# A change to a kernel

A Trainium2 kernel in Tile. Each change is traced through the code before it is run; then its result is given, and at the end why.

## The inputs

From the reference program:

~~~python
kernel_name = 'mk_conv_attn_hybrid_d2_conv_nchw256_a6ef21'
~~~

The reference program's inputs, by name, type and shape:

~~~text
x: float32 [4, 256, 64, 64]
L0_conv_Wq: float32 [256, 256]
L0_conv_bq: float32 [256]
L0_conv_Wk: float32 [256, 256]
L0_conv_bk: float32 [256]
L0_conv_Wv: float32 [256, 256]
L0_conv_bv: float32 [256]
L0_conv_Wo: float32 [256, 256]
L0_conv_bo: float32 [256]
L1_attn_Wp: float32 [128, 256]
L1_attn_bp: float32 [128]
L1_attn_Wg: float32 [1, 128]
L1_ffn_router_w: float32 [8, 256]
L1_ffn_w1: float32 [8, 256, 256]
L1_ffn_b1: float32 [8, 256]
L1_ffn_w2: float32 [8, 256, 256]
L1_ffn_b2: float32 [8, 256]
~~~

## The kernel

This version passes the check below.

~~~python
from contextlib import ExitStack
import concourse.bass as bass
import concourse.tile as tile
from concourse import mybir
from concourse.masks import make_identity
from concourse._compat import with_exitstack
FP = mybir.dt.float32
AF = mybir.ActivationFunctionType
ALU = mybir.AluOpType
AX = mybir.AxisListType
PSUM = bass.MemoryType.PSUM
P = 128
NEG = -1.0e30
def steps(*gens):
    for g in gens:
        yield from g
@with_exitstack
def hybrid_block_kernel(ctx: ExitStack, tc: tile.TileContext, ins: dict, out: bass.AP):
    nc = tc.nc
    x = ins["x"]
    B, C, HW = x.shape
    W = 64
    NC = C // P
    TB = 512
    NT = TB // P
    NBI = HW // TB
    NB = B * NBI
    E = ins["w1b"].shape[0]
    WIN = 64
    GRP = C // 32
    SCALE = float(C) ** -0.5
    EPS = 1e-5
    XBUFS = 3
    TBUFS = 4
    XW = TB + 2 * W
    AHEAD = NBI
    FETCH = 2
    I32, U32 = mybir.dt.int32, mybir.dt.uint32
    ENG = mybir.EngineType
    GROUPS = (*[2] * 13, *[1] * 6)
    assert sum(GROUPS) == NB
    first_of = [sum(GROUPS[:k]) for k in range(len(GROUPS))]
    where = [(k, j) for k, n in enumerate(GROUPS) for j in range(n)]
    U = 2
    UP = U * P
    slots_of = [2 * n * TB // UP for n in GROUPS]
    slots_of[0] -= E - 1
    slots_of[-1] += 2 * (E - 1)
    assert slots_of[0] > 0
    first_slot = [sum(slots_of[:k]) for k in range(len(GROUPS) + 1)]
    SLOTS = max(slots_of)
    N = B * HW
    ROOM = N + UP
    RW = C + 2 * E
    IN_RANGE = "a slot's expert and row are computed on the chip from counts of a known sum"
    const = ctx.enter_context(tc.tile_pool(name="const", bufs=1))
    xsp = ctx.enter_context(tc.tile_pool(name="xsp", bufs=3))
    xp = ctx.enter_context(tc.tile_pool(name="xp", bufs=XBUFS))
    xtp = ctx.enter_context(tc.tile_pool(name="xtp", bufs=TBUFS))
    vp = ctx.enter_context(tc.tile_pool(name="vp", bufs=3))
    w1p = ctx.enter_context(tc.tile_pool(name="w1p", bufs=1))
    w2p = ctx.enter_context(tc.tile_pool(name="w2p", bufs=2))
    w3p = ctx.enter_context(tc.tile_pool(name="w3p", bufs=3))
    w4p = ctx.enter_context(tc.tile_pool(name="w4p", bufs=4))
    rowp = ctx.enter_context(tc.tile_pool(name="rowp", bufs=7))
    w1sp = ctx.enter_context(tc.tile_pool(name="w1sp", bufs=3))
    hbm = ctx.enter_context(tc.tile_pool(name="hbm", bufs=1, space=bass.MemoryType.DRAM))
    ps_a = ctx.enter_context(tc.tile_pool(name="ps_a", bufs=5, space=PSUM))
    ps_s = ctx.enter_context(tc.tile_pool(name="ps_s", bufs=3, space=PSUM))
    xt, xT = {}, {}
    def load_x(g):
        if g >= NB:
            return
        b, i = divmod(g, NBI)
        t = xp.tile([P, NC, XW], FP, tag="x", name=f"x_{g}")
        lo, hi = max(0, i * TB - W), min(HW, i * TB + TB + W)
        at = lo - (i * TB - W)
        nc.sync.dma_start(
            t[:, :, at : at + hi - lo], x[b, :, lo:hi].rearrange("(c p) n -> p c n", p=P)
        )
        xt[g] = t
    def load_xT(g):
        if g >= NB:
            return
        b, i = divmod(g, NBI)
        t = xtp.tile([P, NT, C], FP, tag="xT", name=f"xT_{g}")
        nc.sync.dma_start(
            t, ins["xT"][b, i * TB : (i + 1) * TB, :].rearrange("(t p) c -> p t c", p=P)
        )
        xT[g] = t
    xs_of, stats = {}, {}
    def load_xs(g):
        if g >= NB:
            return
        b, i = divmod(g, NBI)
        pool, tag = (xtp, "xT") if g < NBI and g % 3 else (xsp, "xs")
        t = pool.tile([P, NC, TB], FP, tag=tag, name=f"xs_{g}")
        nc.sync.dma_start(
            t, x[b, :, i * TB : (i + 1) * TB].rearrange("(c p) n -> p c n", p=P)
        )
        xs_of[g] = t
    def channel_stats(g):
        if g >= NB:
            return
        b, i = divmod(g, NBI)
        t = xs_of.pop(g)
        if i == 0:
            stats[b] = w2p.tile([P, NC, NBI, 6], FP, tag="stats", name=f"stats_{b}")
        for c in range(NC):
            inst = nc.vector.bn_stats(stats[b][:, c, i, :], t[:, c, :])
            if b:
                tc.keep_in_program_order(inst)
    for g in range(NBI):
        load_xs(g)
        channel_stats(g)
    for g in range(XBUFS):
        load_x(g)
    def load_const(name, shape, src):
        t = const.tile(shape, FP, tag=name, name=name)
        nc.scalar.dma_start(t, src)
        return t
    def proj_w(*names):
        t = w2p.tile([P, len(names), NC, C], FP, tag="xc", name=names[0])
        for n, name in enumerate(names):
            nc.scalar.dma_start(t[:, n], ins[name].rearrange("(c p) o -> p c o", p=P))
        return (t[:, n] for n in range(len(names)))
    wqT, wkT = proj_w("WqT", "WkT")
    wvT, wo = proj_w("WvT", "Wo")
    bq, bk, bv = (load_const(n, [P, NC], ins[n]) for n in ("bq", "bk", "bv"))
    outb = const.tile([P, C], FP, tag="outb", name="outb")
    nc.scalar.dma_start(outb, ins["bo"].partition_broadcast(P))
    A = ins["WpT"].shape[1]
    wpr = const.tile([P, NC, A + E], FP, tag="wpr", name="wpr")
    nc.scalar.dma_start(wpr[:, :, 0:A], ins["WpT"].rearrange("(c p) a -> p c a", p=P))
    nc.scalar.dma_start(wpr[:, :, A:], ins["rwT"].rearrange("(c p) e -> p c e", p=P))
    bp = load_const("bp", [P, A], ins["bp"].partition_broadcast(P))
    wg = load_const("wg", [P, A], ins["wg"].partition_broadcast(P))
    F1 = NC * C
    w1b = const.tile([P, E, F1 + NC], FP, tag="w1b", name="w1b")
    w2 = const.tile([P, E, NC, C], FP, tag="w2", name="w2")
    b2b = const.tile([P, E, C], FP, tag="b2b", name="b2b")
    def load_experts():
        nc.sync.dma_start(w1b, ins["w1b"].rearrange("e p n -> p e n"))
        for e in range(E):
            nc.sync.dma_start(w2[:, e], ins["w2"][e].rearrange("(c p) f -> p c f", p=P))
        nc.sync.dma_start(b2b, ins["b2"].partition_broadcast(P))
    ident = const.tile([P, P], FP, tag="ident", name="ident")
    make_identity(nc, ident)
    nhalf = const.tile([P, 4], FP, tag="nhalf", name="nhalf")
    nc.gpsimd.memset(nhalf, -0.5)
    gavg = const.tile([P, P], FP, tag="gavg", name="gavg")
    nc.gpsimd.memset(gavg, 1.0 / GRP)
    gview = gavg.rearrange("p (j k) -> p j k", k=GRP)
    nc.gpsimd.affine_select(
        out=gview, in_=gview, compare_op=ALU.is_ge, fill=0.0,
        base=0, pattern=[[-GRP, P // GRP], [0, GRP]], channel_multiplier=1,
    )
    nc.gpsimd.affine_select(
        out=gview, in_=gview, compare_op=ALU.is_ge, fill=0.0,
        base=GRP - 1, pattern=[[GRP, P // GRP], [0, GRP]], channel_multiplier=-1,
    )
    NK = 4 * W
    mask = const.tile([P, NK], FP, tag="mask", name="mask")
    nc.gpsimd.memset(mask, NEG)
    pads = const.tile([P, 3], FP, tag="pads", name="pads")
    nc.gpsimd.memset(pads, NEG)
    for r in range(2):
        part = mask[r * W : (r + 1) * W]
        near = part[:, r * W : (r + 3) * W].rearrange("p (a w) -> p a w", w=W)
        nc.gpsimd.memset(near, 0.0)
        for sign in (1, -1):
            nc.gpsimd.affine_select(
                out=near, in_=near, compare_op=ALU.is_ge, fill=NEG,
                base=1, pattern=[[0, 3], [-sign, W]], channel_multiplier=sign,
            )
        for edge in (0, W - 1):
            nc.gpsimd.affine_select(
                out=pads[r * W : (r + 1) * W], in_=pads[r * W : (r + 1) * W],
                compare_op=ALU.not_equal, fill=0.0,
                base=-edge, pattern=[[0, 3]], channel_multiplier=1,
            )
    logits = []
    for n in range(4):
        t = const.tile([P, NK + 3], FP, tag=f"logits_{n}", name=f"logits_{n}")
        nc.gpsimd.tensor_copy(t[:, NK:], pads)
        logits.append(t)
    band = const.tile([P, P], FP, tag="band", name="band")
    nc.gpsimd.memset(band, 1.0)
    nc.gpsimd.affine_select(
        out=band, in_=band, compare_op=ALU.is_ge, fill=0.0,
        base=0, pattern=[[1, P]], channel_multiplier=-1,
    )
    nc.gpsimd.affine_select(
        out=band, in_=band, compare_op=ALU.is_ge, fill=0.0,
        base=WIN - 1, pattern=[[-1, P]], channel_multiplier=1,
    )
    bandl = const.tile([P, WIN], FP, tag="bandl", name="bandl")
    nc.gpsimd.memset(bandl, 1.0)
    nc.gpsimd.affine_select(
        out=bandl[0:WIN], in_=bandl[0:WIN], compare_op=ALU.is_ge, fill=0.0,
        base=0, pattern=[[1, WIN]], channel_multiplier=-1,
    )
    nc.gpsimd.affine_select(
        out=bandl[WIN:P], in_=bandl[WIN:P], compare_op=ALU.is_ge, fill=0.0,
        base=-1, pattern=[[-1, WIN]], channel_multiplier=1,
    )
    before_ = const.tile([P, P], FP, tag="before", name="before")
    nc.gpsimd.memset(before_, 1.0)
    nc.gpsimd.affine_select(
        out=before_, in_=before_, compare_op=ALU.is_gt, fill=0.0,
        base=0, pattern=[[1, P]], channel_multiplier=-1,
    )
    ones = const.tile([P, P], FP, tag="ones", name="ones")
    nc.gpsimd.memset(ones, 1.0)
    def iota(name, shape, pattern, base=0, by_partition=0):
        t = const.tile(shape, FP, tag=name, name=name)
        nc.gpsimd.iota(
            t, pattern=pattern, base=base, channel_multiplier=by_partition,
            allow_small_or_imprecise_dtypes=True,
        )
        return t
    favour = iota("favour", [P, NT, E], [[0, NT], [-1, E]], base=E)
    region = iota("region", [P, E], [[ROOM, E]])
    place = iota("place", [P, NT], [[P, NT]], by_partition=1)
    upto = const.tile([1, E, E], FP, tag="upto", name="upto")
    nc.gpsimd.memset(upto, 1.0)
    nc.gpsimd.affine_select(
        out=upto, in_=upto, compare_op=ALU.is_ge, fill=0.0,
        base=0, pattern=[[1, E], [-1, E]], channel_multiplier=0,
    )
    slot_no = iota("slot_no", [1, SLOTS], [[1, SLOTS]])
    slot_row = iota("slot_row", [1, SLOTS], [[UP, SLOTS]])
    given = const.tile([1, E], FP, tag="given", name="given")
    nc.gpsimd.memset(given, 0.0)
    base = const.tile([1, E + 1], FP, tag="base", name="base")
    nc.gpsimd.memset(base, float(E * ROOM))
    blank = const.tile([P, U, RW], FP, tag="blank", name="blank")
    nc.gpsimd.memset(blank, 0.0)
    nc.vector.tensor_scalar_add(
        blank[:, :, C + E :].bitcast(U32), place[:, 0:U].unsqueeze(2).to_broadcast([P, U, E]),
        float(N),
    )
    rows_in = hbm.tile([E * ROOM + UP, RW], FP, tag="rows_in", name="rows_in")
    def rows_at(at):
        return rows_in[bass.ds(at, UP), :].rearrange("(t p) r -> p t r", p=P)
    nc.sync.dma_start(rows_at(E * ROOM), blank)
    stored = [
        nc.sync.dma_start(
            out[N:, :].rearrange("(t p) c -> p t c", p=P), blank[:, :, 0:C]
        ).ins
    ]
    def rsqrt(out_, var, eps, n, name):
        ve = w4p.tile([P, 4], FP, tag="ve", name=f"ve_{name}")
        nc.vector.tensor_scalar_add(ve[:, :n], var, eps)
        nc.gpsimd.tensor_tensor(out_, ve[:, :n], nhalf[:, :n], ALU.pow)
    def rsqrt_v(out_, var, eps, n, name):
        def four(tag, dtype=FP):
            return w4p.tile([P, 4], dtype, tag=tag, name=f"{tag}_{name}")[:, :n]
        ve, guess, t = four("nve"), four("guess", I32), four("nt")
        nc.vector.tensor_scalar_add(ve, var, eps)
        nc.vector.tensor_single_scalar(guess, ve.bitcast(I32), 1, op=ALU.arith_shift_right)
        nc.vector.tensor_scalar(guess, guess, -1.0, float(0x5F3759DF), ALU.mult, ALU.add)
        y = guess.bitcast(FP)
        for last in (False, False, True):
            nc.vector.tensor_mul(t, y, y)
            nc.vector.scalar_tensor_tensor(t, t, -0.5, ve, ALU.mult, ALU.mult)
            new = out_ if last else y
            nc.vector.scalar_tensor_tensor(new, t, 1.5, y, ALU.add, ALU.mult)
    qk = const.tile([P, NC, C], FP, tag="qk", name="qk")
    qb = const.tile([P, NC], FP, tag="qb", name="qb")
    vo = const.tile([P, NC, C + 1], FP, tag="vo", name="vo")
    qbk = const.tile([P, 1], FP, tag="qbk", name="qbk")
    bqb = w3p.tile([P, 2, NC, P], FP, tag="xl_tok", name="bqb")
    for ci in range(NC):
        nc.gpsimd.tensor_copy(bqb[:, 0, ci, :], bq[:, ci : ci + 1].to_broadcast([P, P]))
        nc.gpsimd.tensor_copy(bqb[:, 1, ci, :], bv[:, ci : ci + 1].to_broadcast([P, P]))
    def product(dst, pairs, n, name):
        ps = ps_a.tile([P, n], FP, tag="a", name=f"pw_{name}")
        for k, (lhsT, rhs) in enumerate(pairs):
            nc.tensor.matmul(ps, lhsT, rhs, start=(k == 0), stop=(k == NC - 1))
        return ps
    for c in range(NC):
        cols = slice(c * P, (c + 1) * P)
        both = range(NC)
        ps = product(qk, [(wqT[:, o, cols], wkT[:, o, :]) for o in both], C, f"qk{c}")
        nc.scalar.mul(qk[:, c, :], ps, SCALE)
        ps = product(qb, [(wkT[:, o, cols], bq[:, o : o + 1]) for o in both], 1, f"qb{c}")
        nc.scalar.mul(qb[:, c : c + 1], ps, SCALE)
        ps = product(vo, [(wvT[:, o, cols], wo[:, o, :]) for o in both], C, f"vo{c}")
        nc.scalar.copy(vo[:, c, 0:C], ps)
        ps = product(vo, [(wqT[:, o, cols], bk[:, o : o + 1]) for o in both], 1, f"u{c}")
        nc.scalar.mul(vo[:, c, C : C + 1], ps, SCALE)
    ps = product(qbk, [(bqb[:, 0, o, :], bk[:, o : o + 1]) for o in range(NC)], 1, "qbk")
    nc.scalar.mul(qbk, ps, SCALE)
    ps = product(outb, [(bqb[:, 1, o, :], wo[:, o, :]) for o in range(NC)], C, "outb")
    nc.vector.tensor_add(outb, outb, ps)
    mean_c = const.tile([P, P], FP, tag="mean_c", name="mean_c")
    nc.gpsimd.memset(mean_c, 1.0 / C)
    ps = product(wpr, [(mean_c, wpr[:, ci, :]) for ci in range(NC)], A + E, "wpr")
    for ci in range(NC):
        nc.vector.tensor_sub(wpr[:, ci, :], wpr[:, ci, :], ps)
    norm = {}
    def image_norm(b):
        mv = w2p.tile([P, NC, 2], FP, tag="imv", name=f"imv_{b}")
        for c in range(NC):
            nc.vector.bn_aggr(mv[:, c, :], stats[b][:, c].rearrange("p i s -> p (i s)"))
        mean = w2p.tile([P, NC], FP, tag="imean", name=f"imean_{b}")
        nc.vector.tensor_copy(mean, mv[:, :, 0])
        gm = ps_a.tile([P, NC], FP, tag="a", name=f"gm_{b}")
        nc.tensor.matmul(gm, gavg, mean, start=True, stop=True)
        spread = w2p.tile([P, NC], FP, tag="ispread", name=f"ispread_{b}")
        nc.vector.tensor_sub(spread, mean, gm)
        nc.vector.tensor_mul(spread, spread, spread)
        nc.vector.tensor_add(spread, spread, mv[:, :, 1])
        gv = ps_a.tile([P, NC], FP, tag="a", name=f"gv_{b}")
        nc.tensor.matmul(gv, gavg, spread, start=True, stop=True)
        vc = w2p.tile([P, NC], FP, tag="ivc", name=f"ivc_{b}")
        nc.vector.scalar_tensor_tensor(vc, gv, EPS, mv[:, :, 1], ALU.mult, ALU.add)
        rc = w2p.tile([P, NC], FP, tag="irc", name=f"irc_{b}")
        rsqrt_v(rc, vc, EPS * EPS, NC, f"c{b}")
        norm[b] = (mean, rc)
    xn, vt, v0, qt, ct = {}, {}, {}, {}, {}
    def produce(g):
        if g >= NB:
            return
        b, i = divmod(g, NBI)
        if i == 0:
            image_norm(b)
        mean, rc = norm[b]
        t = xn[g] = xt.pop(g)
        lo = W if i == 0 else 0
        hi = XW - W if i == NBI - 1 else XW
        for c in range(NC):
            tc.keep_in_program_order(nc.vector.tensor_scalar(
                t[:, c, lo:hi], t[:, c, lo:hi], mean[:, c : c + 1], rc[:, c : c + 1],
                ALU.subtract, ALU.mult,
            ))
        if lo:
            nc.gpsimd.memset(t[:, :, 0:lo], 0.0)
        if hi < XW:
            nc.gpsimd.memset(t[:, :, hi:XW], 0.0)
        yield
        v = vp.tile([P, NT, C + 1], FP, tag="v", name=f"v_{g}")
        vt[g] = v
        if i == 0:
            v0[b] = w1p.tile([P, C + 1], FP, tag="v0", name=f"v0_{b}")
        for j in range(0 if i == 0 else 1, NT + 1):
            ps = ps_a.tile([P, C + 1], FP, tag="a", name=f"psv_{g}_{j}")
            for ci in range(NC):
                nc.tensor.matmul(
                    ps, t[:, ci, j * P : (j + 1) * P], vo[:, ci, :],
                    start=(ci == 0), stop=(ci == NC - 1),
                )
            nc.scalar.copy(v[:, j - 1, :] if j else v0[b], ps)
            if j == 2:
                yield
        yield
        first = v0[b] if i == 0 else vt[g - 1][:, NT - 1, :]
        qdotb = w2p.tile([P, NT], FP, tag="qdotb", name=f"qdotb_{g}")
        ct[g] = qdotb
        H = P // 2
        nc.scalar.activation(
            qdotb[0:H, 0:1], first[H:P, C : C + 1], AF.Identity, bias=qbk[H:P]
        )
        nc.scalar.activation(
            qdotb[0:H, 1:NT], v[H:P, 0 : NT - 1, C], AF.Identity, bias=qbk[H:P]
        )
        nc.scalar.activation(qdotb[H:P, :], v[0:H, :, C], AF.Identity, bias=qbk[0:H])
        q = w2p.tile([P, NC, TB], FP, tag="q", name=f"q_{g}")
        qt[g] = q
        for co in range(NC):
            ps = ps_a.tile([P, TB], FP, tag="a", name=f"psq_{g}_{co}")
            for ci in range(NC):
                nc.tensor.matmul(
                    ps, qk[:, ci, co * P : (co + 1) * P], t[:, ci, W : W + TB],
                    start=(ci == 0), stop=(ci == NC - 1),
                )
            nc.scalar.activation(q[:, co, :], ps, AF.Identity, bias=qb[:, co : co + 1])
            if co == NC - 1:
                tc.keep_in_program_order(nc.vector.tensor_add(
                    xT[g], xT[g], outb.unsqueeze(1).to_broadcast([P, NT, C])
                ))
            yield
    def token_norm(srcs, name, rsqrt=rsqrt):
        mv = w2p.tile([P, NT, 2], FP, tag="tmv", name=f"tmv_{name}")
        for t, src in enumerate(srcs):
            st = w4p.tile([P, 6], FP, tag="tst", name=f"tst_{name}_{t}")
            nc.vector.bn_stats(st, src)
            nc.vector.bn_aggr(mv[:, t, :], st)
        rstd = w2p.tile([P, NT], FP, tag="trstd", name=f"trstd_{name}")
        rsqrt(rstd, mv[:, :, 1], 1e-5, NT, name)
        return mv, rstd
    wxs, sums, table, norm1 = {}, {}, {}, {}
    hots, chosens, tokens = {}, {}, {}
    dispatched = {k: [] for k in range(len(GROUPS))}
    latest = []
    def paced(inst):
        if latest:
            tc.add_manual_dep(
                inst.ins, latest[-1].name,
                mybir.DependencyInfo(mybir.DependencyClass.Sync, mybir.DependencyReason.DATA),
                reason="pace of the indirect transfers",
            )
        return inst
    def attend(g):
        if g >= NB:
            return
        b, i = divmod(g, NBI)
        t_, v, q, x1T = xn.pop(g), vt[g], qt.pop(g), xT[g]
        first = v0[b] if i == 0 else vt[g - 1][:, NT - 1, :]
        def softmax(pair):
            top = w4p.tile([P, 2], FP, tag="stop", name=f"stop_{g}_{pair}")
            rows = []
            for u in range(2):
                t = pair + u
                ps = ps_a.tile([P, NK], FP, tag="a", name=f"pss_{g}_{t}")
                for ci in range(NC):
                    nc.tensor.matmul(
                        ps, q[:, ci, t * P : (t + 1) * P], t_[:, ci, t * P : t * P + NK],
                        start=(ci == 0), stop=(ci == NC - 1),
                    )
                s = logits[t]
                nc.vector.tensor_tensor_reduce(
                    out=s[:, 0:NK], in0=ps, in1=mask, scale=1.0, scalar=pads[:, 0:1],
                    op0=ALU.add, op1=ALU.max, accum_out=top[:, u : u + 1],
                )
                rows.append(s)
            qdotb = ct[g][:, pair : pair + 2]
            nc.vector.tensor_add(top, top, qdotb)
            nc.vector.tensor_sub(top, qdotb, top)
            pe = w2p.tile([P, 2, NK + 3], FP, tag="pe", name=f"pe_{g}_{pair}")
            den = w4p.tile([P, 2], FP, tag="den", name=f"den_{g}_{pair}")
            for u in range(2):
                nc.scalar.activation(
                    pe[:, u, :], rows[u], AF.Exp, bias=top[:, u : u + 1],
                    accum_out=den[:, u : u + 1],
                )
            nc.vector.reciprocal(den, den)
            return pe, den
        def apply(pair, pe, den):
            pt = ps_a.tile([P, 2, 2, P], FP, tag="a", name=f"ptp_{g}_{pair}")
            for u in range(2):
                for j in range(2):
                    nc.tensor.transpose(pt[:, u, j, :], pe[:, u, j * P : (j + 1) * P], ident)
            pT = w2p.tile([P, 2, 2, P], FP, tag="pT", name=f"pT_{g}_{pair}")
            latest.append(nc.scalar.copy(pT, pt).ins)
            yield
            ps = ps_a.tile([P, 2, C], FP, tag="a", name=f"psc_{g}_{pair}")
            for u in range(2):
                t = pair + u
                vals = (v[:, t - 1, 0:C] if t else first[:, 0:C], v[:, t, 0:C])
                for j in range(2):
                    nc.tensor.matmul(
                        ps[:, u, :], pT[:, u, j, :], vals[j], start=(j == 0), stop=(j == 1)
                    )
            for u in range(2):
                nc.vector.scalar_tensor_tensor(
                    x1T[:, pair + u, :], ps[:, u, :], den[:, u : u + 1], x1T[:, pair + u, :],
                    ALU.mult, ALU.add,
                )
            yield
        got = [softmax(0)]
        yield
        got.append(softmax(2))
        yield
        yield from apply(0, *got[0])
        yield from apply(2, *got[1])
        load_x(g + XBUFS)
        norm1[g] = token_norm([x1T[:, t, :] for t in range(NT)], f"a{g}")
    def tail(g):
        if not 0 <= g < NB:
            return
        b, i = divmod(g, NBI)
        x1T = xT.pop(g)
        xc = w2p.tile([P, NC, TB], FP, tag="xc", name=f"xc_{g}")
        for c in range(NC):
            pt = ps_a.tile([P, TB], FP, tag="a", name=f"ptx_{g}_{c}")
            for t in range(NT):
                nc.tensor.transpose(
                    pt[:, t * P : (t + 1) * P], x1T[:, t, c * P : (c + 1) * P], ident
                )
            nc.scalar.copy(xc[:, c, :], pt)
        yield
        mv, rstd = norm1.pop(g)
        pj = w2p.tile([P, NT, A], FP, tag="pj", name=f"pj_{g}")
        y8 = w2p.tile([P, NT, E], FP, tag="y8", name=f"y8_{g}")
        for pair in range(0, NT, 2):
            ps = ps_a.tile([P, 2, A + E], FP, tag="a", name=f"psp_{g}_{pair}")
            for u in range(2):
                t = pair + u
                for ci in range(NC):
                    nc.tensor.matmul(
                        ps[:, u, :], xc[:, ci, t * P : (t + 1) * P], wpr[:, ci, :],
                        start=(ci == 0), stop=(ci == NC - 1),
                    )
            for u in range(2):
                t = pair + u
                nc.vector.scalar_tensor_tensor(
                    pj[:, t, :], ps[:, u, 0:A], rstd[:, t : t + 1], bp, ALU.mult, ALU.add
                )
            nc.vector.tensor_copy(y8[:, pair : pair + 2, :], ps[:, :, A:])
            yield
        nc.scalar.activation(pj, pj, AF.Tanh)
        nc.vector.tensor_mul(pj, pj, wg.unsqueeze(1).to_broadcast([P, NT, A]))
        z = w2p.tile([P, NT], FP, tag="z", name=f"z_{g}")
        nc.vector.tensor_reduce(z, pj, AX.X, ALU.add)
        yield
        nc.scalar.activation(z, z, AF.Exp, scale=-1.0)
        yield
        wx = w2p.tile([P, NT, C + 1 + E], FP, tag="wx", name=f"wx_{g}")
        wxs[g] = wx
        nc.vector.tensor_scalar_add(z, z, 1.0)
        nc.vector.reciprocal(wx[:, :, C], z)
        gr = w2p.tile([P, NT], FP, tag="gr", name=f"gr_{g}")
        nc.vector.tensor_mul(gr, wx[:, :, C], rstd)
        for t in range(NT):
            nc.vector.tensor_scalar(
                wx[:, t, 0:C], x1T[:, t, :], mv[:, t, 0:1], gr[:, t : t + 1],
                ALU.subtract, ALU.mult,
            )
        nc.vector.tensor_mul(
            wx[:, :, C + 1 :], y8, gr.unsqueeze(2).to_broadcast([P, NT, E])
        )
        yield
        wl = w1p.tile([P, NT, C + 1 + E], FP, tag="wl", name=f"wl_{g}")
        if i == 0:
            nc.vector.memset(wl[WIN:P, 0, :], 0.0)
        else:
            nc.scalar.copy(wl[WIN:P, 0, :], wxs[g - 1][WIN:P, NT - 1, :])
        nc.scalar.copy(wl[WIN:P, 1:NT, :], wx[WIN:P, 0 : NT - 1, :])
        nc.scalar.copy(wl[0:WIN], wx[0:WIN])
        yield
        t2 = x1T
        lg = w2p.tile([P, NT, E], FP, tag="lg", name=f"lg_{g}")
        for t in range(NT):
            ps = ps_a.tile([P, C + 1 + E], FP, tag="a", name=f"psw_{g}_{t}")
            nc.tensor.matmul(ps[0:WIN], bandl, wl[:, t, :], start=True, stop=True)
            nc.tensor.matmul(ps[WIN:P], band[:, WIN:P], wx[:, t, :], start=True, stop=True)
            rden = w4p.tile([P, 1], FP, tag="rden", name=f"rden_{g}_{t}")
            nc.vector.reciprocal(rden, ps[:, C : C + 1])
            nc.vector.scalar_tensor_tensor(
                t2[:, t, :], ps[:, 0:C], rden, x1T[:, t, :], ALU.mult, ALU.add
            )
            nc.vector.scalar_tensor_tensor(
                lg[:, t, :], ps[:, C + 1 :], rden, y8[:, t, :], ALU.mult, ALU.add
            )
            if t == 1:
                yield
        mv, rstd = token_norm([t2[:, t, :] for t in range(NT)], f"f{g}", rsqrt_v)
        tok = w3p.tile([P, NT, RW], FP, tag="xl_tok", name=f"tok_{g}")
        for t in range(NT):
            nc.vector.tensor_scalar(
                tok[:, t, 0:C], t2[:, t, :], mv[:, t, 0:1], rstd[:, t : t + 1],
                ALU.subtract, ALU.mult,
            )
        scale = w2p.tile([P, 2, NT], FP, tag="scale", name=f"scale_{g}")
        nc.vector.tensor_scalar_add(scale[:, 0, :], rstd, 1.0)
        nc.vector.scalar_tensor_tensor(
            scale[:, 1, :], mv[:, :, 0], -1.0, rstd, ALU.mult, ALU.mult
        )
        for t in range(NT):
            nc.scalar.activation(
                t2[:, t, :], t2[:, t, :], AF.Identity,
                scale=scale[:, 0, t : t + 1], bias=scale[:, 1, t : t + 1],
            )
        inst = nc.sync.dma_start(
            out[g * TB : (g + 1) * TB, :].rearrange("(t p) c -> p t c", p=P), t2
        ).ins
        tc.declare_no_dep(inst, group="adds", reason="sums of other blocks' rows")
        tc.add_to_no_dep_group("stores", inst)
        stored.append(inst)
        load_xT(g + TBUFS)
        yield
        all_e = [P, NT, E]
        hot = hots[g] = w2p.tile([P, 2, NT, E], FP, tag="hot", name=f"hot_{g}")
        comb = w2p.tile([P, 2, NT], FP, tag="comb", name=f"comb_{g}")
        best = w2p.tile([P, 2, NT], FP, tag="best", name=f"best_{g}")
        for c in range(2):
            nc.vector.tensor_reduce(best[:, c, :], lg, AX.X, ALU.max)
            at = w2p.tile(all_e, FP, tag="at", name=f"at_{g}_{c}")
            nc.vector.tensor_tensor(
                at, lg, best[:, c, :].unsqueeze(2).to_broadcast(all_e), ALU.is_ge
            )
            nc.vector.tensor_mul(at, at, favour)
            first = w2p.tile([P, NT], FP, tag="first", name=f"first_{g}_{c}")
            nc.vector.tensor_reduce(first, at, AX.X, ALU.max)
            nc.vector.tensor_tensor(
                hot[:, c], at, first.unsqueeze(2).to_broadcast(all_e), ALU.is_equal
            )
            if c == 0:
                nc.vector.scalar_tensor_tensor(lg, hot[:, 0], NEG, lg, ALU.mult, ALU.add)
        diff = w2p.tile([P, NT], FP, tag="diff", name=f"diff_{g}")
        nc.vector.tensor_sub(diff, best[:, 0, :], best[:, 1, :])
        nc.vector.tensor_mul(diff, diff, rstd)
        nc.scalar.activation(diff, diff, AF.Tanh, scale=0.5)
        nc.vector.tensor_scalar(comb[:, 0, :], diff, 0.5, 0.5, ALU.mult, ALU.add)
        nc.vector.tensor_scalar(comb[:, 1, :], diff, -0.5, 0.5, ALU.mult, ALU.add)
        chosen = w2p.tile([P, NT, E], FP, tag="chosen", name=f"chosen_{g}")
        nc.vector.tensor_add(chosen, hot[:, 0], hot[:, 1])
        weight = w2p.tile([P, 2, NT, E], FP, tag="weight", name=f"weight_{g}")
        nc.vector.tensor_mul(
            weight, hot, comb.unsqueeze(3).to_broadcast([P, 2, NT, E])
        )
        nc.vector.tensor_add(tok[:, :, C : C + E], weight[:, 0], weight[:, 1])
        nc.vector.tensor_scalar_add(
            tok[:, :, C + E :].bitcast(U32), place.unsqueeze(2).to_broadcast([P, NT, E]),
            float(g * TB),
        )
        chosens[g] = chosen
        tokens[g] = tok
        yield
    def ranks(g):
        if not 0 <= g < NB:
            return
        k, j = where[g]
        n_blocks = GROUPS[k]
        hot = hots.pop(g)
        chosen, tok = chosens.pop(g), tokens.pop(g)
        yield
        yield
        psk = ps_a.tile([P, 2, NT, E], FP, tag="a", name=f"psk2_{g}")
        flat = chosen.rearrange("p t e -> p (t e)")
        nc.tensor.matmul(
            psk[:, 0].rearrange("p t e -> p (t e)"), before_, flat, start=True, stop=True
        )
        nc.tensor.matmul(
            psk[:, 1].rearrange("p t e -> p (t e)"), ones, flat, start=True, stop=True
        )
        so_far = w2p.tile([P, NT + 1, E], FP, tag="so_far", name=f"so_far_{g}")
        nc.vector.tensor_copy(so_far[:, 0, :], region if g == 0 else sums[g - 1][:, NT, :])
        for t in range(NT):
            nc.vector.tensor_add(so_far[:, t + 1, :], so_far[:, t, :], psk[:, 1, t, :])
        sums[g] = so_far
        row = w2p.tile([P, NT, E], FP, tag="row", name=f"row_{g}")
        nc.vector.tensor_add(row, psk[:, 0], so_far[:, 0:NT, :])
        own = w2p.tile([P, 2, NT, E], FP, tag="own", name=f"own_{g}")
        nc.vector.tensor_mul(own, hot, row.unsqueeze(1).to_broadcast([P, 2, NT, E]))
        rowf = w2p.tile([P, 2, NT], FP, tag="rowf", name=f"rowf_{g}")
        nc.vector.tensor_reduce(rowf, own, AX.X, ALU.add)
        rows = w3p.tile([P, 2, NT], U32, tag="rows", name=f"rows_{g}")
        nc.vector.tensor_copy(rows, rowf)
        yield
        def dispatch(inst):
            for i in range(k + 1):
                tc.declare_no_dep(
                    inst, group=f"dispatch_{i}", reason="no two tokens have one row"
                )
            tc.declare_no_dep(inst, group="fetch", reason="fetched rows are not written again")
            tc.add_to_no_dep_group(f"dispatch_{k}", inst)
            dispatched[k].append(inst)
            return inst
        def give(t, c):
            return nc.gpsimd.indirect_dma_start(
                out=rows_in[:, :],
                out_offset=bass.IndirectOffsetOnAxis(ap=rows[:, c, t : t + 1], axis=0),
                in_=tok[:, t, :], in_offset=None,
            )
        for t in range(NT):
            for c in range(2):
                if not first_of[3] <= g < NB - 2:
                    give_rows(0, k)
                    dispatch(paced(give(t, c)).ins)
                else:
                    waiting.append((k, lambda t=t, c=c: in_turn(
                        dispatch(give(t, c).ins), adds[-1:], given_rows
                    )))
            yield
        if j < n_blocks - 1:
            return
        n_slots, final = slots_of[k], g == NB - 1
        if final:
            pad = w2p.tile([1, E], I32, tag="pad", name=f"pad_{k}")
            nc.vector.tensor_copy(pad, so_far[0:1, NT, :])
            for e in range(E):
                at = nc.values_load(
                    pad[0:1, e : e + 1], engines=[ENG.SP], min_val=0, max_val=E * ROOM - UP,
                    skip_runtime_bounds_check_because=IN_RANGE,
                )
                dispatch(nc.sync.dma_start(rows_at(at), blank).ins)
            yield
        def small(name, shape=(1, E), dtype=FP):
            return w1p.tile(list(shape), dtype, tag=name, name=f"{name}_{k}")
        full = small("full", dtype=I32)
        nc.vector.scalar_tensor_tensor(
            full, so_far[0:1, NT, :], float(UP - 1) if final else 0.0, region[0:1],
            ALU.add, ALU.subtract,
        )
        nc.vector.tensor_single_scalar(full, full, UP.bit_length() - 1, op=ALU.arith_shift_right)
        slots, ends, end, start = small("slots"), small("ends", (1, E, E)), small("end"), small("start")
        nc.vector.tensor_copy(slots, full)
        nc.vector.tensor_sub(slots, slots, given)
        nc.vector.tensor_mul(ends, upto, slots.unsqueeze(1).to_broadcast([1, E, E]))
        nc.vector.tensor_reduce(end, ends, AX.X, ALU.add)
        nc.vector.tensor_sub(start, end, slots)
        step = small("step")
        nc.vector.tensor_sub(base[:, 0:E], given, start)
        nc.vector.scalar_tensor_tensor(
            base[:, 0:E], base[:, 0:E], float(UP), region[0:1], ALU.mult, ALU.add
        )
        nc.vector.tensor_sub(step, base[:, 1:], base[:, 0:E])
        yield
        nc.vector.tensor_scalar(start, start, -1.0, float(n_slots), ALU.mult, ALU.add)
        nc.vector.scalar_tensor_tensor(start, start, 0.0, slots, ALU.max, ALU.min)
        nc.vector.tensor_add(given, given, start)
        by_e = [1, n_slots, E]
        past = w1p.tile([1, SLOTS, E], FP, tag="past", name=f"past_{k}")[:, 0:n_slots]
        nc.vector.tensor_tensor(
            past, slot_no[:, 0:n_slots].unsqueeze(2).to_broadcast(by_e),
            end.unsqueeze(1).to_broadcast(by_e), ALU.is_ge,
        )
        which = small("which", (1, SLOTS))[:, 0:n_slots]
        nc.vector.tensor_reduce(which, past, AX.X, ALU.add)
        tab = table[k] = w3p.tile([1, 2, SLOTS], I32, tag="tab", name=f"tab_{k}")
        nc.vector.tensor_scalar_min(tab[:, 0, 0:n_slots], which, float(E - 1))
        yield
        nc.vector.tensor_mul(past, past, step.unsqueeze(1).to_broadcast(by_e))
        first_row = small("first_row", (1, SLOTS))[:, 0:n_slots]
        nc.vector.tensor_reduce(first_row, past, AX.X, ALU.add)
        nc.vector.scalar_tensor_tensor(
            first_row, first_row, base[:, 0:1], slot_row[:, 0:n_slots], ALU.add, ALU.add
        )
        nc.vector.tensor_scalar_min(tab[:, 1, 0:n_slots], first_row, float(E * ROOM))
        ready.append(k)
        yield
    ready = []
    adds = []
    waiting, given_rows = [], []
    def in_turn(inst, others, own):
        for d in others:
            tc.add_manual_dep(
                inst, d.name,
                mybir.DependencyInfo(
                    mybir.DependencyClass.NoSync, mybir.DependencyReason.SCHED_ONLY
                ),
                reason="order of the indirect transfers",
            )
        own.append(inst)
    def give_rows(n, k=None):
        while waiting and (n > 0 or k is not None and waiting[0][0] <= k):
            waiting.pop(0)[1]()
            n -= 1
    def experts():
        total = first_slot[-1]
        of = [(k, n) for k in range(len(GROUPS)) for n in range(slots_of[k])]
        def load(m, what, engines, most):
            k, n = of[m]
            return nc.values_load(
                table[k][0:1, what, n : n + 1], engines=list(engines), min_val=0,
                max_val=most, skip_runtime_bounds_check_because=IN_RANGE,
            )
        def expert_of(m, engines=(ENG.PE, ENG.DVE)):
            return load(m, 0, engines, E - 1)
        def fetch(m):
            k = of[m][0]
            assert k in ready
            give_rows(0, k)
            at = load(m, 1, [ENG.SP], E * ROOM)
            xs = rowp.tile([P, U, RW], FP, tag="xs", name=f"sx_{m}")
            inst = nc.sync.dma_start(xs, rows_at(at)).ins
            for i in range(k + 1, len(GROUPS)):
                tc.declare_no_dep(
                    inst, group=f"dispatch_{i}", reason="its rows are of groups up to its own"
                )
            tc.add_to_no_dep_group("fetch", inst)
            for d in dispatched[k]:
                tc.add_manual_dep(
                    inst, d.name,
                    mybir.DependencyInfo(mybir.DependencyClass.Sync, mybir.DependencyReason.DATA),
                    reason="rows of the slot",
                )
            return xs
        def matrix(m):
            e = expert_of(m, [ENG.Activation])
            w1s = w1sp.tile([P, F1 + NC], FP, tag="w1s", name=f"w1s_{m}")
            nc.scalar.copy(w1s, w1b[:, e, :])
            return w1s
        def pixels(m, xs):
            pt = ps_s.tile([P, NC, UP], FP, tag="s", name=f"ptx_{m}")
            for c in range(NC):
                for t in range(U):
                    nc.tensor.transpose(
                        pt[:, c, t * P : (t + 1) * P], xs[:, t, c * P : (c + 1) * P], ident
                    )
            xc = w2p.tile([P, NC, UP], FP, tag="sxc", name=f"xc_{m}")
            nc.scalar.copy(xc, pt)
            return xc
        def hidden(m, w1s, xc):
            ps = ps_s.tile([P, NC, UP], FP, tag="s", name=f"psh_{m}")
            for f in range(NC):
                for ci in range(NC):
                    o = ci * C + f * P
                    nc.tensor.matmul(
                        ps[:, f, :], w1s[:, o : o + P], xc[:, ci, :],
                        start=(ci == 0), stop=(ci == NC - 1),
                    )
            h = w2p.tile([P, NC, UP], FP, tag="sh", name=f"h_{m}")
            for f in range(NC):
                inst = nc.scalar.activation(
                    h[:, f, :], ps[:, f, :], AF.Gelu, bias=w1s[:, F1 + f : F1 + f + 1]
                )
            latest.append(inst.ins)
            return h
        def output(m, e, h, xs):
            ps = ps_s.tile([P, U, C], FP, tag="s", name=f"psy_{m}")
            ys = xs[:, :, 0:C]
            done[m] = xs
            for t in range(U):
                for f in range(NC):
                    nc.tensor.matmul(
                        ps[:, t, :], h[:, f, t * P : (t + 1) * P], w2[:, e, f, :],
                        start=(f == 0), stop=(f == NC - 1),
                    )
                nc.vector.tensor_add(ys[:, t, :], ps[:, t, :], b2b[:, e, :])
                nc.vector.tensor_scalar_mul(
                    ys[:, t, :], ys[:, t, :], xs[:, t, bass.ds(e + C, 1)]
                )
                yield
        def add(m, xs):
            k, n = of[m]
            behind = adds[-U:]
            if n == 0:
                at = 1 + sum(GROUPS[:k])
                behind = behind + stored[0 if k == 0 else at : at + GROUPS[k]]
            for t in range(U):
                inst = nc.gpsimd.indirect_dma_start(
                    out=out, out_offset=bass.IndirectOffsetOnAxis(
                        ap=xs[:, t, C + E : C + E + 1].bitcast(U32), axis=0
                    ),
                    in_=xs[:, t, 0:C], in_offset=None, compute_op=ALU.add,
                ).ins
                tc.declare_no_dep(
                    inst, group="stores", keep=behind, reason="rows of a later group's blocks"
                )
                tc.declare_no_dep(
                    inst, group="adds", keep=behind, reason="behind the slot before, no other"
                )
                for d in behind:
                    tc.add_manual_dep(
                        inst, d.name,
                        mybir.DependencyInfo(
                            mybir.DependencyClass.Sync, mybir.DependencyReason.DATA
                        ),
                        reason="sums of one row",
                    )
                tc.add_to_no_dep_group("adds", inst)
                in_turn(inst, given_rows[-2:], [])
                adds.append(inst)
            give_rows(2)
        raw = {m: fetch(m) for m in range(FETCH)}
        xcs, hs, done = {}, {}, {}
        for m in range(-2, total + 1):
            if FETCH <= m + 2 + FETCH < total:
                raw[m + 2 + FETCH] = fetch(m + 2 + FETCH)
            if m + 2 < total:
                xcs[m + 2] = matrix(m + 2), pixels(m + 2, raw[m + 2])
            yield
            if 0 <= m + 1 < total:
                hs[m + 1] = expert_of(m + 1), hidden(m + 1, *xcs.pop(m + 1))
            yield
            if m > 0:
                add(m - 1, done.pop(m - 1))
            if 0 <= m < total:
                yield from output(m, *hs.pop(m), raw.pop(m))
    for g in range(TBUFS):
        load_xT(g)
    for _ in produce(0):
        pass
    STEPS, LAG = {NB: 14, NB + 1: 8}, 0.35
    begins = [at + 2 + LAG for at in first_of[1:]] + [NB + 2.0]
    knots = [(at, max(0, n - FETCH - 1)) for at, n in zip(begins, first_slot)]
    stream, done = experts(), 0
    def follow(at):
        nonlocal done
        due = 0
        for (a, m), (b, n) in zip(knots, knots[1:]):
            if at >= a:
                due = m + (n - m) * min(1.0, (at - a) / (b - a))
        while done < 2 * U * due:
            done += 1
            next(stream, None)
    for g in range(AHEAD, AHEAD + 2):
        load_xs(g)
    for g in range(NB + 2):
        load_xs(g + AHEAD + 2)
        channel_stats(g + AHEAD)
        gens = [attend(g), ranks(g - 2), tail(g - 1), produce(g + 1)]
        if g == 1:
            load_experts()
        n = 0
        while gens:
            for gen in list(gens):
                if next(gen, gens) is gens:
                    gens.remove(gen)
                    continue
                n += 1
                follow(g + min(n / STEPS.get(g, 27), 0.999))
    for _ in stream:
        pass
def kernel(**inputs):
    import numpy as np
    import concourse.bacc as bacc
    from concourse.bass_utils import run_bass_kernel_spmd
    def chunks(v):
        return np.moveaxis(v.reshape(*v.shape[:-1], -1, P), -1, 0)
    x = np.asarray(inputs["x"])
    B, C, H, W = x.shape
    conv, attn, ffn = (
        lambda n, k=k: np.asarray(inputs[k + n]) for k in ("L0_conv_", "L1_attn_", "L1_ffn_")
    )
    laid = {
        "x": x.reshape(B, C, H * W),
        "xT": np.moveaxis(x.reshape(B, C, H * W), 1, 2),
        **{n + "T": conv(n).T for n in ("Wq", "Wk", "Wv")},
        "Wo": conv("Wo"),
        **{n: chunks(conv(n)) for n in ("bq", "bk", "bv")},
        "bo": conv("bo"),
        "WpT": attn("Wp").T,
        "bp": attn("bp"),
        "wg": attn("Wg").reshape(-1),
        "rwT": ffn("router_w").T,
        "w1b": np.concatenate(
            [
                np.moveaxis(ffn("w1").reshape(-1, C // P, P, C), 1, 2).reshape(-1, P, C // P * C),
                np.moveaxis(ffn("b1").reshape(-1, C // P, P), 1, 2),
            ],
            axis=2,
        ),
        "w2": ffn("w2"),
        "b2": ffn("b2"),
    }
    nc = bacc.Bacc("TRN2", target_bir_lowering=False, num_devices=1)
    arrays, aps = {}, {}
    for name, a in laid.items():
        a = np.ascontiguousarray(a)
        arrays[f"in_{name}"] = a
        aps[name] = nc.dram_tensor(f"in_{name}", a.shape, FP, kind="ExternalInput").ap()
    out = nc.dram_tensor("out", (B * H * W + 2 * P, C), FP, kind="ExternalOutput").ap()
    with tile.TileContext(nc) as tc:
        hybrid_block_kernel(tc, aps, out)
    r = run_bass_kernel_spmd(nc, [arrays], core_ids=[0])
    return np.moveaxis(r.results[0]["out"][: B * H * W].reshape(B, H, W, C), -1, 1)
~~~

## The check

Each version is built for the chip and then run in the instruction-level simulator with its race detector on. The run must end, and the outputs must be finite and agree with the reference within bounds. A version can fail by a data race, a semaphore race, a deadlock, NaN or inf, wrong values, a read of memory that it has not written, or a refusal by the build. The simulator fills memory that was never written with NaN and refuses most reads of bytes that still belong to an earlier tile. Tile gives a tile its slot at its first write; tiles of one tag take their slots in the order in which the code first writes them, while other ready work may be reordered; a deadlock over slots is found when the kernel is built.

## Change 1, to the kernel above

~~~diff
--- before.py
+++ after.py
@@ -159,14 +159,14 @@
         out=gview, in_=gview, compare_op=ALU.is_ge, fill=0.0,
         base=GRP - 1, pattern=[[GRP, P // GRP], [0, GRP]], channel_multiplier=-1,
     )
-    NK = 4 * W
+    NK = 3 * W
     mask = const.tile([P, NK], FP, tag="mask", name="mask")
     nc.gpsimd.memset(mask, NEG)
     pads = const.tile([P, 3], FP, tag="pads", name="pads")
     nc.gpsimd.memset(pads, NEG)
     for r in range(2):
         part = mask[r * W : (r + 1) * W]
-        near = part[:, r * W : (r + 3) * W].rearrange("p (a w) -> p a w", w=W)
+        near = part.rearrange("p (a w) -> p a w", w=W)
         nc.gpsimd.memset(near, 0.0)
         for sign in (1, -1):
             nc.gpsimd.affine_select(
@@ -179,11 +179,15 @@
                 compare_op=ALU.not_equal, fill=0.0,
                 base=-edge, pattern=[[0, 3]], channel_multiplier=1,
             )
-    logits = []
+    logits, exps = [], []
     for n in range(4):
         t = const.tile([P, NK + 3], FP, tag=f"logits_{n}", name=f"logits_{n}")
         nc.gpsimd.tensor_copy(t[:, NK:], pads)
         logits.append(t)
+    for n in range(2):
+        t = const.tile([P, 2, NK + 2 * W], FP, tag=f"exps_{n}", name=f"exps_{n}")
+        nc.gpsimd.memset(t, 0.0)
+        exps.append(t)
     band = const.tile([P, P], FP, tag="band", name="band")
     nc.gpsimd.memset(band, 1.0)
     nc.gpsimd.affine_select(
@@ -415,10 +419,12 @@
                 t = pair + u
                 ps = ps_a.tile([P, NK], FP, tag="a", name=f"pss_{g}_{t}")
                 for ci in range(NC):
-                    nc.tensor.matmul(
-                        ps, q[:, ci, t * P : (t + 1) * P], t_[:, ci, t * P : t * P + NK],
-                        start=(ci == 0), stop=(ci == NC - 1),
-                    )
+                    for r in (0, W):
+                        at = t * P + r
+                        nc.tensor.matmul(
+                            ps[r : r + W], q[:, ci, at : at + W], t_[:, ci, at : at + NK],
+                            start=(ci == 0), stop=(ci == NC - 1),
+                        )
                 s = logits[t]
                 nc.vector.tensor_tensor_reduce(
                     out=s[:, 0:NK], in0=ps, in1=mask, scale=1.0, scalar=pads[:, 0:1],
@@ -428,30 +434,45 @@
             qdotb = ct[g][:, pair : pair + 2]
             nc.vector.tensor_add(top, top, qdotb)
             nc.vector.tensor_sub(top, qdotb, top)
-            pe = w2p.tile([P, 2, NK + 3], FP, tag="pe", name=f"pe_{g}_{pair}")
+            pe = exps[pair // 2]
             den = w4p.tile([P, 2], FP, tag="den", name=f"den_{g}_{pair}")
             for u in range(2):
                 nc.scalar.activation(
-                    pe[:, u, :], rows[u], AF.Exp, bias=top[:, u : u + 1],
+                    pe[:, u, W : W + NK + 3], rows[u], AF.Exp, bias=top[:, u : u + 1],
                     accum_out=den[:, u : u + 1],
                 )
             nc.vector.reciprocal(den, den)
             return pe, den
         def apply(pair, pe, den):
-            pt = ps_a.tile([P, 2, 2, P], FP, tag="a", name=f"ptp_{g}_{pair}")
+            pts = [
+                ps_a.tile([P, 2, 2, W], FP, tag="a", name=f"ptp_{g}_{pair}_{n}") for n in range(2)
+            ]
             for u in range(2):
                 for j in range(2):
-                    nc.tensor.transpose(pt[:, u, j, :], pe[:, u, j * P : (j + 1) * P], ident)
-            pT = w2p.tile([P, 2, 2, P], FP, tag="pT", name=f"pT_{g}_{pair}")
-            latest.append(nc.scalar.copy(pT, pt).ins)
+                    for n, pt in enumerate(pts):
+                        own, at = slice(n * W, n * W + W), (1 - n) * W + j * P
+                        nc.tensor.transpose(
+                            pt[:, u, j, :], pe[own, u, at : at + P], ident[own, own]
+                        )
+            pT = w2p.tile([P, 2, 2, 2, W], FP, tag="pT", name=f"pT_{g}_{pair}")
+            for n, pt in enumerate(pts):
+                inst = nc.scalar.copy(pT[:, n], pt)
+            latest.append(inst.ins)
             yield
             ps = ps_a.tile([P, 2, C], FP, tag="a", name=f"psc_{g}_{pair}")
             for u in range(2):
                 t = pair + u
                 vals = (v[:, t - 1, 0:C] if t else first[:, 0:C], v[:, t, 0:C])
-                for j in range(2):
+                for n in range(2):
+                    own = slice(n * W, n * W + W)
                     nc.tensor.matmul(
-                        ps[:, u, :], pT[:, u, j, :], vals[j], start=(j == 0), stop=(j == 1)
+                        ps[own, u, :], pT[:, n, u, n, :], vals[n], start=True, stop=False
+                    )
+                for n in range(2):
+                    own = slice(n * W, n * W + W)
+                    nc.tensor.matmul(
+                        ps[own, u, :], pT[own, n, u, 1 - n, :], vals[1 - n][own],
+                        start=False, stop=True,
                     )
             for u in range(2):
                 nc.vector.scalar_tensor_tensor(
@@ -505,10 +526,9 @@
         z = w2p.tile([P, NT], FP, tag="z", name=f"z_{g}")
         nc.vector.tensor_reduce(z, pj, AX.X, ALU.add)
         yield
-        nc.scalar.activation(z, z, AF.Exp, scale=-1.0)
-        yield
         wx = w2p.tile([P, NT, C + 1 + E], FP, tag="wx", name=f"wx_{g}")
         wxs[g] = wx
+        nc.scalar.activation(z, z, AF.Exp, scale=-1.0)
         nc.vector.tensor_scalar_add(z, z, 1.0)
         nc.vector.reciprocal(wx[:, :, C], z)
         gr = w2p.tile([P, NT], FP, tag="gr", name=f"gr_{g}")
@@ -657,8 +677,7 @@
             )
         for t in range(NT):
             for c in range(2):
-                if not first_of[3] <= g < NB - 2:
-                    give_rows(0, k)
+                if g < first_of[2]:
                     dispatch(paced(give(t, c)).ins)
                 else:
                     waiting.append((k, lambda t=t, c=c: in_turn(
@@ -893,7 +912,7 @@
                     gens.remove(gen)
                     continue
                 n += 1
-                follow(g + min(n / STEPS.get(g, 27), 0.999))
+                follow(g + min(n / STEPS.get(g, 26), 0.999))
     for _ in stream:
         pass
 def kernel(**inputs):
~~~

### Trace

1. The hunks in order.
 - Mask: `NK` goes from 256 to 192, and `near` spans all of `part`.
 - Logits become [P,195]. Two constants `exps_0/1`, [P,2,320], are zeroed by `nc.gpsimd.memset`.
 - Scores: four matmuls per tile, writing `ps[r : r + W]` in one bank.
 - Softmax output: `pe = exps[pair // 2]`, written at columns 64..258. Tag `pe` goes away.
 - `apply`: two `pts` of tag `a`, `pT` as [P,2,2,2,64], and four matmuls per `u`.
 - `tail`: one `yield` removed, and the Exp moved below the `wx` tile call.
 - `ranks`: the direct path only for `g < first_of[2]`; all later gives go to `waiting`.
 - Pacing: the default step count goes from 27 to 26.

2. Score keys. For t=0, r=0, queries 0..63 read keys 0..191 of `t_`; r=64 reads keys 64..255. The old mask for half r left columns r*W to (r+3)*W open, so these are the same 192 keys. `part` is [64,192] and rearranges to 3 by 64, with the same select patterns. For t=3, r=64, `at`=448 and the end is 640, which equals `XW` = 512+128. No read leaves the tile.

3. Do the two interleaved groups clear each other's bits? Order: ci=0 r=0 start, ci=0 r=64 start, then the two ci=1 matmuls. The Trainium skill's PSUM page gives the zero region as the bank times the quadrants written. M=64 at partition 0 takes quadrants 0-1 and at 64 takes 2-3, so they are disjoint. Both matmuls use K=128, so only column tiles differ.

4. Layout of `exps`. The activation takes 195 inputs of `rows[u]` into `pe[:, u, W : W + NK + 3]`, 195 columns. Columns 64..255 are probabilities, 256..258 the pad terms, and 0..63 and 259..319 keep the memset zeros. No transposed byte is unwritten. The tiles are allocated once, so the next block's Exp waits on this block's transposes through Tile's tracking.

5. Transposes. n=0: `at` = 64 + j*128, columns 64..191 and 192..319, so row q of block j is key j*128+q. n=1: `at` = j*128, columns 0..127 and 128..255; column c is key c, because this half started at key 64. Input [64,128] against `ident[own, own]` gives [128,64], matching `pt[:, u, j, :]`. The identity block 64..127 is itself an identity at the data's partitions.

6. Do the pad terms reach the values? They sit in n=0, j=1 at rows 64..66. The matmul that uses it reads `pT[own, n, u, 1 - n, :]` with own = 0..63, keys 128..191. For n=1 the partial matmul takes j=0 rows 64..127, keys 64..127. The full matmuls take n=0 j=0 (keys 0..127) and n=1 j=1 (keys 128..255). Each half therefore sums its 192 keys exactly once, with `vals[1 - n][own]` on the same partitions. The pads stay out of the sum but count in `den`, as before.

7. Accumulation in `psc`. For u=0: start on quadrants 0-1, start on 2-3, then one accumulating matmul into each. The u=1 start clears those bits in the bank, but u=0 is already complete. TensorE completes matmuls in program order, so no partial sum is overwritten.

8. Is there a row-tile collision? Transposes of n=0 and n=1 use row tiles 0 and 64 and both write 128 partitions; they have separate banks through `pts`. The partial matmuls are row tile 0 to partitions 0..63 and row tile 64 to partitions 64..127, in one bank. The PSUM page quotes a bank-wide caution for row tiles, while its measured collision is per bank and quadrant, with different quadrants of a bank being separate. Here the quadrants differ. This is the most exposed place: the measured rule likely closes it, the quoted caution does not.

9. PSUM slots. Tag `a` has 5 banks and `apply` holds two `pts`, then one `psc`. Each pt is released by its own scalar copy, which needs no later bank. No cycle over slots appears.

10. SBUF. New: 2*2*320*4 = 5120 bytes. Removed: two `pe` slots of 2072 (4144), four logits shrunk by 256 (1024), mask 256. Before padding the total falls by 304 bytes.

11. `tail`. `z` is still written by the reduce before Exp, and Exp precedes the add. `wx` is first written by the reciprocal, after Exp, so the order of first writes is unaffected.

12. Can a fetch now meet `assert k in ready`? Call 4d+1 of the stream starts m=d-1 and fetches slot d+3, so slot n is fetched once `due` exceeds n-3, the knot value. For group k that is `first_of[k+1]` + 2.35 or later, while `ranks` of its last block ends in iteration `first_of[k+1]` + 1. The last group's knot is NB+2, so it is fetched only in the closing loop. Changing 27 to 26 does not touch this.

13. Newly deferred blocks 4 and 5 (group 2) keep reading `tok_4` and `tok_5`. Does `tok_7` take its slot (3 buffers) before those reads are emitted? `tok_7` is written in iteration 8, in tail's eighth call: 6+7+7+5 = 25 steps precede it, about 8.96. Group 2's fetch comes just after 8.35 and runs `give_rows(0, k)`, emitting every give left. A middle one-block group has its fetch at g+3.35 and the reuse at g+4 or later. `rows` is reused later still.

14. The end. Block 30 queues in iteration 32 and its group 17 is fetched after 33.35; at 8 steps that is n=3. Block 31 queues in iteration 33. The pads are dispatched directly, ahead of its gives, but they write rows from `so_far[0:1, NT, :]` on, which no token owns. Fetch of group 18 flushes the gives, then adds a Sync dependency on each of `dispatched[k]`, pads included.

15. For g<4 `waiting` is empty, so the removed `give_rows(0, k)` there did nothing. For deferred gives the scheduling edges point to adds already emitted, and later adds point to gives already emitted. That is acyclic.

16. Forecast: no fault follows from the steps. The riskiest access is the pair of row-tiled matmuls sharing `psc`'s bank, closed by `ps[own, u, :]` keeping them in different quadrants. A pass is expected, with a bank conflict as the main residual risk.

Verdict before the run: it passes the check (chance of passing: 80 in 100).

### Result

The version passed the check. It also gave the right result on a Trainium2 chip.

## Why change 1 passed

A near version failed with a data race:

~~~text
PsumBankConflict: PSUM bank conflict (core 0): PE WRITE(ptp_0_0_432) and the earlier PE WRITE(ptp_0_0_432) both use PSUM bank 4, partitions 0-31, and nothing orders them: the earlier instruction is PE instruction #59 and engine PE is only synchronized with PE instructions through #54. PSUM collision: two Tensor Engine matmuls from different row tiles (stationary operands at SBUF partitions 0 and 64, tiling mode 64x128) write the same PSUM bank quadrant (partitions 0-127 and 0-127) without ordering. The PE array runs different row tiles of one tiling mode concurrently; on trn2 this is NRT error 1004 (PSUM_COLLISION) at 4 or more fp32 columns per matmul and silently wrong sums at 1-2 columns.
[cut]
~~~

From that version to this one (the hunks that bear on the fault; one other is left out):

~~~diff
--- before.py
+++ after.py
@@ -445,14 +445,18 @@
             return pe, den
         def apply(pair, pe, den):
-            pt = ps_a.tile([P, 2, 2, P], FP, tag="a", name=f"ptp_{g}_{pair}")
+            pts = [
+                ps_a.tile([P, 2, 2, W], FP, tag="a", name=f"ptp_{g}_{pair}_{n}") for n in range(2)
+            ]
             for u in range(2):
                 for j in range(2):
-                    for r in (0, W):
-                        own, at = slice(r, r + W), W - r + j * P
+                    for n, pt in enumerate(pts):
+                        own, at = slice(n * W, n * W + W), (1 - n) * W + j * P
                         nc.tensor.transpose(
-                            pt[:, u, j, own], pe[own, u, at : at + P], ident[own, own]
+                            pt[:, u, j, :], pe[own, u, at : at + P], ident[own, own]
                         )
-            pT = w2p.tile([P, 2, 2, P], FP, tag="pT", name=f"pT_{g}_{pair}")
-            latest.append(nc.scalar.copy(pT, pt).ins)
+            pT = w2p.tile([P, 2, 2, 2, W], FP, tag="pT", name=f"pT_{g}_{pair}")
+            for n, pt in enumerate(pts):
+                inst = nc.scalar.copy(pT[:, n], pt)
+            latest.append(inst.ins)
             yield
             ps = ps_a.tile([P, 2, C], FP, tag="a", name=f"psc_{g}_{pair}")
~~~

The weak place is `apply`, where K=64 operations run from row tiles 0 and 64. The deciding rule, given by the message and by the Trainium skill's PSUM page, is that matmuls of different row tiles of one tiling mode must not write the same bank quadrant unordered.

Each transpose writes 128 partitions, all four quadrants. The near version put both halves into one `pt`, at `pt[:, u, j, own]`: one bank (2*2*128*4 = 2048 bytes) and disjoint columns, which does not help. The message names two writes of `ptp_0_0_432`, stationary operands at partitions 0 and 64, partitions 0-127 each. This version allocates two `pts`, and `for n, pt in enumerate(pts)` gives each row tile its own tile of tag `a`. The transposes left in one bank share a row tile.

The partial value matmuls still share the bank of `ps`, but `ps[own, u, :]` sends row tile 0 to partitions 0-63 and row tile 64 to 64-127: disjoint quadrants. The page's quoted bank-wide caution is broader than its measured case; this version passed the detector and gave the right result on the chip.

The numbers hold because each half sums its 192 keys once: 128 by the full matmul, 64 by the partial one. The zeroed `exps` margins reach no sum; their memset keeps the transposes from reading unwritten bytes.

The trace in hindsight. The forecast was right. Step 8 decided it: separate banks for the transposes, separate quadrants for the partial matmuls. The result settles its open doubt about the bank-wide caution for this pair.

Step 14 is false in "The pads are dispatched directly, ahead of its gives". By the pacing, `add` calls `give_rows(2)` after steps 4, 5 and 7 of iteration 33, so six of block 31's eight gives precede the pads. The conclusion survives, since the pads write rows that no token owns.

To carry over. When a K=128 transpose or matmul is split into K=64 halves at partitions 0 and 64, check for each unordered pair of row tiles of one tiling mode that the outputs differ in bank or in 32-partition quadrant; disjoint columns of one bank are not enough.
